# A change to a kernel

A Trainium2 kernel in raw Bass for eight cores. Each change is traced through the code before it is run; then its result is given, and at the end why.

## The inputs

From the reference program:

~~~python
kernel_name = 'mk_seq_postln_d1_jaxref_1024_7f197d'
~~~

The reference program's inputs, by name, type and shape, before any split over the cores:

~~~text
L0_attn_x: float32 [8, 2048, 1024]
L0_attn_W_qkv: float32 [3072, 1024]
L0_attn_b_qkv: float32 [3072]
L0_attn_W_gate: float32 [1024, 1024]
L0_attn_b_gate: float32 [1024]
L0_ffn_wqkv: float32 [2, 1024, 1536]
L0_ffn_q_scale: float32 [2, 64]
L0_ffn_k_scale: float32 [2, 64]
L0_ffn_wo: float32 [2, 512, 1024]
L0_ffn_ln_g: float32 [2, 1024]
L0_ffn_ln_b: float32 [2, 1024]
L0_ffn_w1: float32 [2, 1024, 5460]
L0_ffn_b1: float32 [2, 5460]
L0_ffn_w2: float32 [2, 2730, 1024]
L0_ffn_b2: float32 [2, 1024]
~~~

## The kernel

This version passes the check below. Parts that the changes do not touch are left out, as marked.

~~~python
import numpy as np
import ml_dtypes
from contextlib import ExitStack
import concourse.bass as bass
import concourse.mybir as mybir
from concourse.alu_op_type import AluOpType as OP
from concourse.bass_utils import run_bass_kernel_spmd
F32 = mybir.dt.float32
BF16 = mybir.dt.bfloat16
FP16 = mybir.dt.float16
AX = mybir.AxisListType
AF = mybir.ActivationFunctionType
BB = ml_dtypes.bfloat16
T, D, DJ = 2048, 1024, 8
NB, BT = 4, 512
XW = 16 + BT
HEADS, DH, INNER = 8, 64, 512
WIN = 512
HID = 2730
NPC = 22
TAIL = HID - 21 * 128
QK_SCALE = 8.0
NSTEP = 8
NSLOT = 5
NLOAD = 19
C_K, C_V, C_G, C_Q = 0, 8, 16, 24
C_L, C_LW = 32, 70
O_B1A, O_B1G, O_B2, O_LG, O_LB, O_KS, O_QS = 0, 22, 44, 52, 60, 68, 69
N_VEC = C_L + 2 * C_LW
SEM_NAMES = (
# ... lines 31 to 33 left out
    "k_sb", "kv", "cum", "carry", "t1", "g_lin", "g_exp", "g_ln", "gate", "gated", "s_sum",
    "l_sq", "l_m2", "l_var", "l_ln", "l_rs", "l_mr", "l_mul", "l_ap", "h_mul", "h_ap", "hn", "halo",
    "x1_st0", "x1_st1", "x1_st2", "x1_st3",
    "z_sq", "ss_ln", "rn", "zn", "rot_a", "rot_b", "roped", "v_sb",
# ... lines 38 to 41 left out
def weave(main, side, lo=0.0, hi=1.0):
    out, n, k = [], len(main), 0
    for i, p in enumerate(main):
        out.append(p)
        f = ((i + 1) / n - lo) / (hi - lo)
        upto = len(side) if i == n - 1 else max(0, min(len(side), int(round(f * len(side)))))
        out += side[k:upto]
        k = max(k, upto)
    return out
def a0_pieces(b, m0=0, m1=DJ, split=False):
    return [(k, b, m, x) for m in range(m0, m1) for x in "GKVQ"
            for k in (("a0h", "a0") if split else ("a0",))]
def ln_stats(kind, i):
    out = [("lq", kind, i, 0)]
    for j in range(DJ):
        if j + 1 < DJ:
            out.append(("lq", kind, i, j + 1))
        out.append(("lst", kind, i, j))
    return out + [("lch", kind, i)]
# ... lines 61 to 78 left out
    def spread(u, share):
        nonlocal k
        at = u + share if u < 16 else 16 + 1.6 * share if u == 16 else 17.6 + 0.4 * share
        upto = int(len(fill) * at / 18 + 1e-6)
        out.extend(fill[k:upto])
        k = max(k, upto)
# ... lines 85 to 106 left out
def w1_pieces(n):
    return [("w1", n, c, x) for c in range(NPC - 1) for x in "ga"] + [("w1", n, NPC - 1, "t")]
def w2_pieces(n):
    return [("w2", n, dc, pc) for dc in range(DJ) for pc in range(NPC)]
# ... lines 111 to 164 left out
class Prog:
    def __init__(self, nc):
        self.nc = nc
        self.st = ExitStack()
        self.order = build_order()
        self._number()
        self._declare_dram()
        self._alloc()
        self.S = {n: self.st.enter_context(nc.semaphore(n)) for n in SEM_NAMES}
    def _number(self):
        self.F, self.RB, self.SQ = {}, {}, {}
        self.LQ, self.LAP, self.HC, self.NAP = {}, {}, {}, {}
        self.AI = {}
        filled = sq = lq = ap = halo = hap = 0
        self.HAP = {}
        attn = False
        banks, opened = [0, 1, 2], set()
        for p in self.order:
# ... lines 183 to 205 left out
            if k in ("lq", "qk"):
                self.SQ[p] = sq % 4
                sq += 1
            if k == "lch":
                self.LQ[p[1:]] = lq
                self.LAP[p[1:]] = ap
                self.HAP[p[1:]] = hap
# ... lines 213 to 228 left out
        for p in self.order:
            if p[0] in ("lq", "lst"):
                self.LQ[p[1:3]] = self.LQ[p[1], p[2]]
    def _declare_dram(self):
        nc = self.nc
        def inp(name, shape, dt=F32):
            return nc.dram_tensor(name, shape, dt, kind="ExternalInput").ap()
# ... lines 236 to 248 left out
        self.dout = nc.dram_tensor("outT", [D, T], F32, kind="ExternalOutput").ap()
        self.dx1 = nc.dram_tensor("x1h", [NB, 128, DJ * BT], BF16, kind="Internal").ap()
    def sb(self, name, cols, dtype=BF16):
        return self.st.enter_context(self.nc.sbuf_tensor(name, [128, cols], dtype))
    def _alloc(self):
# ... lines 254 to 261 left out
        self.TAB = self.sb("TAB", 4 * BT, FP16)
        self.SQB = self.sb("SQB", 4 * BT)
        self.RN = self.sb("RN", 2 * BT, F32)
        self.ZN = self.sb("ZN", 2 * BT, FP16)
        self.RA = self.sb("RA", 2 * BT, FP16)
        self.RBT = self.sb("RBT", BT, FP16)
        self.P = self.sb("P", 2 * 1280)
        self.PT = self.sb("PT", 2 * 1280)
        self.MASK = self.sb("MASK", 256)
        self.NM = self.sb("NM", 4, F32)
        self.DEN = self.sb("DEN", 4, F32)
        self.RC = self.sb("RC", 2, F32)
        self.V1 = self.sb("V1", BT, F32)
        self.R = self.sb("R", BT, F32)
        self.MR = self.sb("MR", BT, F32)
        self.RH, self.MRH = (self.R[:].bitcast(BF16)[:, BT * k:BT * (k + 1)] for k in range(2))
        self.TMP = self.sb("TMP", 2 * BT, F32)
        self.SB = self.sb("SB", DJ * BT)
        self.OB = self.SB[:].bitcast(F32)
        self.HN = self.sb("HN", DJ * BT)
        self.GT = self.sb("GT", 2 * BT)
        self.X1 = self.sb("X1", DJ * BT)
        f = self.X1[:].bitcast(F32)
        self.KV, self.CS, self.E = f[:, 0:512], f[:, 512:1024], f[:, 1024:1536]
        self.T1, self.T2 = self.X1[:, 3072:3584], self.X1[:, 3584:4096]
        self.KB, self.GS = self.GT[:, 0:512], self.GT[:, 512:1024]
        self.VEC = self.sb("VEC", N_VEC, F32)
        self.GB = self.sb("GB", 8, F32)
        self.QS = self.sb("QS", 2, F32)
        self.CAR = self.sb("CAR", 8, F32)
        self.CST = self.sb("CST", 4, F32)
        self.ONEM = self.sb("ONEM", 128)
        self.BD = self.sb("BD", 128)
        self.EYE = self.sb("EYE", 128)
        self.SW = self.sb("SW", 128, FP16)
        ps = self.st.enter_context(self.nc.psum_tensor("pR", [128, 3 * 512], F32))
        self.pS = self.st.enter_context(self.nc.psum_tensor("pS", [128, 2048], F32))
        self.pO = self.st.enter_context(self.nc.psum_tensor("pO", [128, 512], F32))
        self.ring = [ps[:, 512 * k:512 * (k + 1)] for k in range(3)]
        self.pT = ps[:, 1024:1536].bitcast(BF16)
        self.XTv = self.XT[:].rearrange("p (j b n) -> p j b n", j=DJ, b=NB)
    def x(self, j, b, shift=0):
        o = (j * NB + b) * XW + 16 - shift
        return self.XT[:, o:o + BT]
    def xs(self, j, b):
        return self.x(j, b, 1 if j >= 4 else 0)
    def xj(self, j0, j1, b, shift=0):
        return self.XTv[:, j0:j1, b, 16 - shift:XW - shift]
    def zbuf(self, t, c):
        return t[:, BT * (c % 2):BT * (c % 2 + 1)]
    def slot(self, i):
        return self.WA[:, 4096 * (i % NSLOT):4096 * (i % NSLOT + 1)]
    def hg(self, c):
        o = 4096 * NSLOT + 512 * c
        return self.WA[:, o:o + 512]
    def sbank(self, k):
        return self.pS[:, 512 * k:512 * (k + 1)]
    def vec(self, l, o):
        c = C_L + C_LW * l + o
        return self.VEC[:, c:c + 1]
    def kt(self, g, slot, lo, hi):
        o = (g * 2 + slot) * BT
        return self.KT[:, o + lo:o + hi]
    def asum(self, b):
        return self.HN if b == 1 else self.SB
    def lsrc(self, kind, i, j):
        if kind == "A":
            return self.asum(i)[:, BT * j:BT * (j + 1)]
        if kind == "F":
            return self.xs(j, i % NB)
        return self.x(j, i)
    @staticmethod
    def window(n, t):
        return (4 - t if n % NB else 0), t + 1
    def pe(self, e):
        S, F = self.S, self.F
        free = [None, None, None]
        halved = None
        n_sc = n_zn = n_ss = n_ro = n_ln = n_ot = 0
        for p in self.order:
            k = p[0]
# ... lines 343 to 346 left out
                bank = self.ring[r]
            if k in ("a0", "a0h"):
                _, b, m, x = p
                i = self.AI[b, m]
                r = self.RB[p[1:]]
                bank = self.ring[r]
                rest = k == "a0" and halved == p[1:]
                if not rest:
                    if free[r]:
                        e.wait_ge(S[free[r][0]], free[r][1])
                    if m == 0 and x == "G":
                        e.wait_ge(S[f"x_in{b}"], 16)
                    if b == 0 and x == "G":
                        e.wait_ge(S[f"wa_in{m}"], 16)
                    if b == 0 and m == 0 and x in "KQ":
                        e.wait_ge(S["wa_kv0" if x == "K" else "wa_q0"], 16)
                w0 = 4096 * m + 1024 * "KVGQ".index(x)
                for j in range(4 if rest else 0, 4 if k == "a0h" else DJ):
                    if b == 0 and m == 0 and x == "G" and j == 4:
                        e.wait_ge(S["x_in0b"], 16)
                    ins = e.matmul(bank, self.WA[:, w0 + 128 * j:w0 + 128 * (j + 1)], self.x(j, b),
                                   start=(j == 0), stop=(j == DJ - 1))
                if k == "a0h":
                    halved = p[1:]
                else:
                    ins.then_inc(S["filled"], 1)
                    free[r] = ({"K": "k_sb", "V": "kv", "G": "g_lin", "Q": "t1"}[x], i + 1)
            elif k == "lst":
                _, kind, i, j = p
                q = self.LQ[kind, i]
                if j == 0:
                    e.wait_ge(S["const_in"], 80)
                    if n_sc:
                        e.wait_ge(S["p_exp"], 2 * n_sc)
                    if n_zn:
                        e.wait_ge(S["zn"], n_zn)
                        e.wait_ge(S["ss_ln"], n_ss)
                    if q:
                        e.wait_ge(S["l_mr"], q)
                e.wait_ge(S["l_sq"], 8 * q + j + 1)
                sq = self.SQ["lq", kind, i, j]
                e.matmul(self.sbank(2), self.ONEM[:], self.lsrc(kind, i, j),
                         start=(j == 0), stop=(j == DJ - 1))
                e.matmul(self.sbank(3), self.ONEM[:], self.SQB[:, BT * sq:BT * (sq + 1)],
                         start=(j == 0), stop=(j == DJ - 1)).then_inc(S["filled"], 1)
                n_ln = q + 1
            elif k == "qk":
                _, n, c = p
                l, b = n // NB, n % NB
                if c == 0:
                    if l == 0:
                        e.wait_ge(S["l_ap"], self.NAP["lap", b, 3])
                        e.wait_ge(S["wqkv_in"], 48)
                        e.wait_ge(S["prep"], 6)
                        if b:
                            e.wait_ge(S["halo"], self.HC["x1", b])
                    else:
                        e.wait_ge(S["x3"], 8 * (b + 1))
                        e.wait_ge(S["wqkv_in"], 96)
                        if b:
                            e.wait_ge(S["halo"], self.HC["x3", b])
                    if n_sc:
                        e.wait_ge(S["p_exp"], 2 * n_sc)
                if c == 2 and n_ln:
                    e.wait_ge(S["l_mr"], n_ln)
                if c >= 3:
                    e.wait_ge(S["zn"], 8 * n + c - 2)
                elif n:
                    e.wait_ge(S["zn"], 8 * n)
                for j in range(DJ):
                    o = 1024 * c + 128 * j
                    ins = e.matmul(self.sbank(c % 3), self.WQKV[:, o:o + 128], self.xs(j, b),
                                   start=(j == 0), stop=(j == DJ - 1))
                ins.then_inc(S["filled"], 1)
            elif k == "ss":
                _, n, c = p
                e.wait_ge(S["z_sq"], 8 * n + c + 1)
                if c == 0:
                    if n_ln:
                        e.wait_ge(S["l_mr"], n_ln)
                if n_ss:
                    e.wait_ge(S["ss_ln"], n_ss)
                q = self.SQ["qk", n, c]
                e.matmul(self.sbank(3), self.BD[:], self.SQB[:, BT * q:BT * (q + 1)],
                         start=True, stop=True).then_inc(S["filled"], 1)
                n_ss += 1
            elif k == "ro":
                n_ro += 1
            elif k == "zs":
                _, n, c = p
                e.wait_ge(S["zn"], 8 * n + c + 1)
                if n_ro:
                    e.wait_ge(S["rot_b"], n_ro)
                if c == 0 and n_ot:
                    e.wait_ge(S["o_sb"], n_ot)
                e.matmul(self.pO[:], self.SW[:], self.zbuf(self.ZN, c),
                         start=True, stop=True).then_inc(S["filled"], 1)
                n_zn += 1
            elif k == "v":
                _, n, t = p
                b = n % NB
                for j in range(DJ):
                    ins = e.matmul(bank, self.xs(j, b)[:, 128 * t:128 * (t + 1)],
                                   self.WQKV[:, 8192 + 512 * j:8192 + 512 * (j + 1)],
                                   start=(j == 0), stop=(j == DJ - 1))
                ins.then_inc(S["filled"], 1)
                free[r] = ("v_sb", 4 * n + t + 1)
            elif k == "sc":
                _, n, u = p
                g, t = u // 4, u % 4
                before, own = self.window(n, t)
                last = before + own - 1
                cuts = sorted({0, before, last, last + 1} | ({1} if before else set())
                              | ({4} if last >= 4 else set()))
                parts = [(1 - n % 2, 128 * (t + a), 128 * (t + z), 128 * a) if a < before else
                         (n % 2, 128 * (a - before), 128 * (z - before), 128 * a)
                         for a, z in zip(cuts, cuts[1:])]
                edges = [(0, 0)] if before else []
                edges.append((128, 128 * last))
                for hd in range(2):
                    if u == 0:
                        e.wait_ge(S["zn"], 8 * n + 8)
                        if hd:
                            e.wait_ge(S["ss_ln"], 8 * n + 8)
                    if hd and n_ln:
                        e.wait_ge(S["l_mr"], n_ln)
                    if n_sc:
                        e.wait_ge(S["p_exp"], 2 * n_sc - 1 + hd)
                    for m0, o in edges:
                        e.matmul(self.pS[:, 1024 * hd + o:1024 * hd + o + 128], self.EYE[:],
                                 self.MASK[:, m0:m0 + 128], start=True, stop=False)
                if t == 0:
                    e.wait_ge(S["roped"], 8 * n + 2 * g + 2)
                for i, (kslot, lo, hi, o) in enumerate(parts):
                    ends = i == len(parts) - 1 or parts[i + 1][3] // 512 > o // 512
                    for hd in range(2):
                        h = slice(64 * hd, 64 * hd + 64)
                        ins = e.matmul(self.pS[:, 1024 * hd + o:1024 * hd + o + hi - lo],
                                       self.QT[h, BT * g + 128 * t:BT * g + 128 * (t + 1)],
                                       self.kt(g, kslot, lo, hi)[h, :], start=False, stop=ends)
                ins.then_inc(S["filled"], 1)
                n_sc += 1
            elif k == "tp":
                _, n, u, hd = p
                U = 16 * n + u
                w = 128 * sum(self.window(n, u % 4))
                e.wait_ge(S["p_norm"], 2 * U + hd + 1)
                for c in range(w // 128):
                    o = 1280 * (U % 2) + w * hd + 128 * c
                    ins = e.transpose(self.pT[:, 128 * c:128 * (c + 1)], self.P[:, o:o + 128],
                                      self.EYE[:])
                ins.then_inc(S["filled"], 1)
                free[2] = ("pt_b" if hd else "pt_a", U + 1)
            elif k == "av":
                _, n, u = p
                g, t = u // 4, u % 4
                U = 16 * n + u
                if u < 4:
                    e.wait_ge(S["v_sb"], 4 * n + t + 1)
                if t == 0:
                    if n_ot:
                        e.wait_ge(S["o_sb"], n_ot)
                    e.wait_ge(S["rot_b"], n_ro)
                e.wait_ge(S["pt_a"], U + 1)
# ... lines 511 to 566 left out
    def act(self, e):
        S, F = self.S, self.F
# ... lines 569 to 571 left out
        for p in self.order:
# ... lines 573 to 580 left out
            elif k == "a0" and p[3] == "G":
                i = self.AI[p[1], p[2]]
                e.wait_ge(S["filled"], F[p])
                if i:
                    e.wait_ge(S["gate"], i)
                e.activation(self.E, self.ring[self.RB[p[1:]]], AF.Relu,
                             bias=self.GB[:, p[2]:p[2] + 1]).then_inc(S["g_lin"], 1)
                e.wait_ge(S["g_lin"], i + 1)
                e.activation(self.E, self.E, AF.Exp, bias=self.CST[:, 0:1],
                             scale=-1.0).then_inc(S["g_exp"], 1)
                e.wait_ge(S["g_exp"], i + 1)
                e.activation(self.E, self.E, AF.Ln, bias=self.CST[:, 1:2]).then_inc(S["g_ln"], 1)
                e.wait_ge(S["g_ln"], i + 1)
                if i:
                    e.wait_ge(S["gated"], i)
                e.activation(self.GS, self.E, AF.Exp, scale=-1.0).then_inc(S["gate"], 1)
            elif k == "lq":
                _, kind, i, j = p
                q = self.LQ[kind, i]
                if kind == "A":
                    e.wait_ge(S["s_sum"], self.AI[i, j] + 1)
                elif kind == "F":
                    e.wait_ge(S["x2"], 8 * i + j + 1)
                    if j == 4 and i % NB:
                        e.wait_ge(S["halo"], self.HC["x2", i])
                else:
                    e.wait_ge(S["x3"], 8 * (NB + i) + j + 1)
                s = self.SQ[p]
                if sq_user[s]:
                    e.wait_ge(S["filled"], sq_user[s])
                e.activation(self.SQB[:, BT * s:BT * (s + 1)], self.lsrc(kind, i, j),
                             AF.Square).then_inc(S["l_sq"], 1)
                sq_user[s] = F["lst", kind, i, j]
            elif k == "lch":
                _, kind, i = p
                q = self.LQ[kind, i]
                e.wait_ge(S["filled"], F["lst", kind, i, DJ - 1])
                if q:
                    e.wait_ge(S["l_rs"], q)
                e.activation(self.V1[:], self.sbank(2), AF.Square).then_inc(S["l_m2"], 1)
                e.wait_ge(S["l_var"], q + 1)
                e.activation(self.V1[:], self.V1[:], AF.Ln).then_inc(S["l_ln"], 1)
                e.wait_ge(S["l_ln"], q + 1)
                if self.HAP[kind, i]:
                    e.wait_ge(S["h_ap"], self.HAP[kind, i])
                if self.LAP[kind, i]:
                    e.wait_ge(S["l_ap"], self.LAP[kind, i])
                e.activation(self.RH if kind == "F" else self.R[:], self.V1[:], AF.Exp,
                             scale=-0.5).then_inc(S["l_rs"], 1)
            elif k == "qk":
                _, n, c = p
                s = self.SQ[p]
                e.wait_ge(S["filled"], F[p])
                if sq_user[s]:
                    e.wait_ge(S["filled"], sq_user[s])
                e.activation(self.SQB[:, BT * s:BT * (s + 1)], self.sbank(c % 3),
                             AF.Square).then_inc(S["z_sq"], 1)
                sq_user[s] = F["ss", n, c]
            elif k == "ss":
                _, n, c = p
                m = 8 * n + c
                rn = self.RN[:, BT * (c % 2):BT * (c % 2 + 1)]
                e.wait_ge(S["filled"], F[p])
                if m >= 2:
                    e.wait_ge(S["zn"], m - 1)
                e.activation(rn, self.sbank(3), AF.Ln, bias=self.CST[:, 2:3]).then_inc(S["ss_ln"], 1)
                e.wait_ge(S["ss_ln"], m + 1)
                e.activation(rn, rn, AF.Exp, scale=-0.5).then_inc(S["rn"], 1)
            elif k == "v":
                _, n, t = p
                vt = 4 * (n % 2) + t
                e.wait_ge(S["filled"], F[p])
                e.copy(self.V[:, BT * vt:BT * (vt + 1)],
                       self.ring[self.RB[p]]).then_inc(S["v_sb"], 1)
            elif k == "sc":
                _, n, u = p
                U = 16 * n + u
                w = 128 * sum(self.window(n, u % 4))
                for hd in range(2):
                    cc = 2 * (U % 2) + hd
                    e.wait_ge(S["s_min"], 2 * U + hd + 1)
                    if hd == 0 and U >= 2:
                        e.wait_ge(S["filled"], F["tp", n, u - 2, 1] if u >= 2 else F["tp", n - 1, u + 14, 1])
                    e.activation(self.P[:, 1280 * (U % 2) + w * hd:1280 * (U % 2) + w * (hd + 1)],
                                 self.pS[:, 1024 * hd:1024 * hd + w], AF.Exp,
                                 bias=self.NM[:, cc:cc + 1], scale=-1.0,
                                 accum_out=self.DEN[:, cc:cc + 1]).then_inc(S["p_exp"], 1)
            elif k == "tp" and p[3] == 1:
                _, n, u, _ = p
                U = 16 * n + u
# ... lines 671 to 691 left out
    def dve(self, e):
        S, F = self.S, self.F
        halo = 0
        e.wait_ge(S["vec_in"], 16)
        e.tensor_scalar(self.GB[:], self.VEC[:, C_G:C_G + 8], 80.0, None,
                        op0=OP.add).then_inc(S["prep"], 1)
        for l in range(2):
            e.tensor_scalar_mul(self.QS[:, l:l + 1], self.vec(l, O_QS),
# ... lines 700 to 703 left out
        e.memset(self.XTv[:, 4:8, 0, 15:16], 0.0).then_inc(S["prep"], 1)
        e.wait_ge(S["prep"], 6)
        for p in self.order:
            k = p[0]
            if k == "a0" and p[3] == "V":
                _, b, m, _ = p
                i = self.AI[b, m]
                e.wait_ge(S["filled"], F[p])
                e.wait_ge(S["k_sb"], i + 1)
                if i:
                    e.wait_ge(S["cum"], i)
                e.scalar_tensor_tensor(self.KV, self.ring[self.RB[p[1:]]],
                                       self.VEC[:, C_V + m:C_V + m + 1], self.KB,
                                       op0=OP.add, op1=OP.mult).then_inc(S["kv"], 1)
                e.wait_ge(S["kv"], i + 1)
                if i:
                    e.wait_ge(S["t1"], i)
                if b:
                    e.wait_ge(S["carry"], self.AI[b - 1, m] + 1)
                e.tensor_tensor_scan(self.CS, self.CST[:, 1:2].broadcast_to((128, BT)), self.KV,
                                     self.CAR[:, m:m + 1] if b else 0.0,
                                     op0=OP.mult, op1=OP.add).then_inc(S["cum"], 1)
                e.wait_ge(S["cum"], i + 1)
                e.tensor_copy(self.CAR[:, m:m + 1], self.CS[:, BT - 1:BT]).then_inc(S["carry"], 1)
            elif k == "a0" and p[3] == "Q":
                _, b, m, _ = p
                i = self.AI[b, m]
                e.wait_ge(S["filled"], F[p])
                e.wait_ge(S["cum"], i + 1)
                if i:
                    e.wait_ge(S["gated"], i)
                e.scalar_tensor_tensor(self.T1, self.ring[self.RB[p[1:]]],
                                       self.VEC[:, C_Q + m:C_Q + m + 1], self.CS,
                                       op0=OP.add, op1=OP.mult).then_inc(S["t1"], 1)
            elif k == "lch":
                _, kind, i = p
                q = self.LQ[kind, i]
                e.wait_ge(S["l_m2"], q + 1)
                e.scalar_tensor_tensor(self.V1[:], self.sbank(3), 1e-5, self.V1[:],
                                       op0=OP.add, op1=OP.subtract).then_inc(S["l_var"], 1)
                e.wait_ge(S["l_rs"], q + 1)
                if self.HAP[kind, i]:
                    e.wait_ge(S["h_ap"], self.HAP[kind, i])
                if self.LAP[kind, i]:
                    e.wait_ge(S["l_ap"], self.LAP[kind, i])
                if kind == "F":
                    e.tensor_tensor(self.MRH, self.sbank(2), self.RH,
                                    op=OP.mult).then_inc(S["l_mr"], 1)
                else:
                    e.tensor_tensor(self.MR[:], self.sbank(2), self.R[:],
                                    op=OP.mult).then_inc(S["l_mr"], 1)
            elif k == "lap":
                _, b, jp = p
                a = self.NAP[p]
                tmp = self.TMP[:].rearrange("p (j n) -> p j n", j=2)
                if a > 1:
                    e.wait_ge(S["l_ap"], a - 1)
                e.tensor_tensor(tmp, self.asum(b)[:].rearrange("p (j n) -> p j n", j=DJ)[:, 2 * jp:2 * jp + 2, :],
                                self.R[:].unsqueeze(1).broadcast_to((128, 2, BT)),
                                op=OP.mult).then_inc(S["l_mul"], 1)
                e.wait_ge(S["l_mul"], a)
                e.wait_ge(S["l_mr"], self.LQ["A", b] + 1)
                e.tensor_tensor(self.xj(2 * jp, 2 * jp + 2, b), tmp,
                                self.MR[:].unsqueeze(1).broadcast_to((128, 2, BT)),
                                op=OP.subtract).then_inc(S["l_ap"], 1)
                if jp == 3 and b < NB - 1:
                    e.wait_ge(S["l_ap"], a)
                    e.tensor_copy(self.XTv[:, 4:8, b + 1, 15:16],
                                  self.XTv[:, 4:8, b, XW - 1:XW]).then_inc(S["halo"], 1)
                    halo += 1
            elif k == "hn":
                _, n, j, step = p
                l, b = n // NB, n % NB
                a = 8 * n + j + 1
                hj = self.HN[:, BT * j:BT * (j + 1)]
                if step == 0:
                    if n == 0:
                        e.wait_ge(S["l_ap"], self.NAP["lap", 1, 3])
                    else:
                        e.wait_ge(S["filled"], F["w1", n - 1, NPC - 1, "t"])
                    e.wait_ge(S["l_rs"], self.LQ["F", n] + 1)
                    e.wait_ge(S["x2"], 8 * n + 8)
                    if j >= 4 and b:
                        e.wait_ge(S["halo"], self.HC["x2", n])
                    e.tensor_tensor(hj, self.xs(j, b), self.RH, op=OP.mult).then_inc(S["h_mul"], 1)
                elif step == 1:
                    e.wait_ge(S["h_mul"], a)
                    e.wait_ge(S["l_mr"], self.LQ["F", n] + 1)
                    e.tensor_tensor(hj, hj, self.MRH, op=OP.subtract).then_inc(S["h_ap"], 1)
                else:
                    e.wait_ge(S["h_ap"], a)
                    e.tensor_scalar(hj, hj, self.vec(l, O_LG + j), self.vec(l, O_LB + j),
                                    op0=OP.mult, op1=OP.add).then_inc(S["hn"], 1)
            elif k == "zn":
                _, n, c = p
                l, m = n // NB, 8 * n + c
                e.wait_ge(S["rn"], m + 1)
                zn, ra = self.zbuf(self.ZN, c), self.zbuf(self.RA, c)
                if m >= 2:
                    e.wait_ge(S["roped"], m - 1)
                scale = self.vec(l, O_KS) if c % 2 == 0 else self.QS[:, l:l + 1]
                e.scalar_tensor_tensor(zn, self.sbank(c % 3), scale,
                                       self.RN[:, BT * (c % 2):BT * (c % 2 + 1)],
                                       op0=OP.mult, op1=OP.mult).then_inc(S["zn"], 1)
                e.wait_ge(S["zn"], m + 1)
                if c == 0:
                    e.wait_ge(S["tab_in"], 16 * (n + 1))
                o = BT * (2 if c % 2 == 0 else 0)
                e.tensor_tensor(ra, zn, self.TAB[:, o:o + BT],
                                op=OP.mult).then_inc(S["rot_a"], 1)
            elif k == "ro":
                _, n, c = p
                m = 8 * n + c
                g = c // 2
                o = BT * (3 if c % 2 == 0 else 1)
                e.wait_ge(S["filled"], F["zs", n, c])
                if m:
                    e.wait_ge(S["roped"], m)
                e.tensor_tensor(self.RBT[:], self.pO[:], self.TAB[:, o:o + BT],
                                op=OP.mult).then_inc(S["rot_b"], 1)
                e.wait_ge(S["rot_a"], m + 1)
                e.wait_ge(S["rot_b"], m + 1)
                dst = self.kt(g, n % 2, 0, BT) if c % 2 == 0 else self.QT[:, BT * g:BT * (g + 1)]
                e.tensor_tensor(dst, self.zbuf(self.RA, c), self.RBT[:], op=OP.add).then_inc(S["roped"], 1)
            elif k == "sc":
                _, n, u = p
                U = 16 * n + u
                w = 128 * sum(self.window(n, u % 4))
                for hd in range(2):
# ... lines 833 to 835 left out
                    if hd == 0 and U >= 2:
                        e.wait_ge(S["p_exp"], 2 * U - 2)
                    e.tensor_reduce(self.NM[:, cc:cc + 1], self.pS[:, 1024 * hd:1024 * hd + w],
                                    axis=AX.X, op=OP.min).then_inc(S["s_min"], 1)
            elif k == "nm":
                _, n, u = p
                U = 16 * n + u
# ... lines 843 to 849 left out
                for hd in range(2):
                    o = 1280 * (U % 2) + w * hd
                    e.tensor_scalar(self.P[:, o:o + w], self.P[:, o:o + w], self.RC[:, hd:hd + 1],
                                    None, op0=OP.mult).then_inc(S["p_norm"], 1)
            elif k == "tp" and p[3] == 0:
                _, n, u, _ = p
                U = 16 * n + u
# ... lines 857 to 860 left out
            elif k == "wo":
# ... lines 862 to 874 left out
                e.tensor_tensor(self.x(m, b), self.ring[self.RB[p]], self.x(m, b),
                                op=OP.add).then_inc(S["x2"], 1)
            elif k == "hal":
                _, n = p
# ... lines 879 to 892 left out
            elif k == "w1" and p[3] != "g":
                _, n, c, x = p
                m = NPC * n + c
                wd = 128 if x == "a" else TAIL
                g0 = BT * (m % 2)
                e.wait_ge(S["filled"], F[p])
                e.wait_ge(S["gelu"], m + 1)
                e.scalar_tensor_tensor(self.hg(c)[0:wd, :], self.ring[self.RB[p]][0:wd, :],
                                       self.vec(n // NB, O_B1A + c)[0:wd, :],
                                       self.GT[0:wd, g0:g0 + BT],
                                       op0=OP.add, op1=OP.mult).then_inc(S["hg"], 1)
            elif k == "w2" and p[3] == NPC - 1:
                _, n, dc, _ = p
                b = n % NB
                e.wait_ge(S["filled"], F[p])
                if dc == 0:
                    e.wait_ge(S["x2"], 8 * n + 8)
                    if n >= NB:
                        e.wait_ge(S["y_add"], 2 * b + 2)
                    if b < NB - 1:
                        e.wait_ge(S["halo"], self.HC["x2", n + 1])
                xt = self.x(dc, b)
                e.scalar_tensor_tensor(xt, self.ring[self.RB[p[:3]]], self.vec(n // NB, O_B2 + dc), xt,
                                       op0=OP.add, op1=OP.add).then_inc(S["x3"], 1)
            elif k == "yadd":
                _, b, h = p
                if h == 0:
                    e.wait_ge(S["h_ap"], 8 * (NB + b) + 8)
                    e.wait_ge(S["x1_ld"], 16 * (b + 1))
                    if b < NB - 1:
                        e.wait_ge(S["halo"], self.HC["x2", NB + b + 1])
                xv = self.xj(4 * h, 4 * h + 4, b)
                e.tensor_tensor(xv, xv, self.X1[:, 2048 * h:2048 * (h + 1)].rearrange(
                    "p (j n) -> p j n", j=4), op=OP.add).then_inc(S["y_add"], 1)
            elif k == "yap":
                _, b, j = p
                a = self.NAP[p]
                u = 2 * b + j // 4
                for jj in ((0, 1) if j == 0 else (j + 1,) if j + 1 < DJ else ()):
                    e.wait_ge(S["l_ap"], a - 1)
                    e.tensor_tensor(self.TMP[:, BT * (jj % 2):BT * (jj % 2 + 1)], self.x(jj, b),
                                    self.R[:], op=OP.mult).then_inc(S["l_mul"], 1)
                e.wait_ge(S["l_mul"], a)
                e.wait_ge(S["l_mr"], self.LQ["Y", b] + 1)
                if u:
                    e.wait_ge(S[f"out_st{j % 4}"], 16 * u)
                e.tensor_tensor(self.OB[:, BT * (j % 4):BT * (j % 4 + 1)],
                                self.TMP[:, BT * (j % 2):BT * (j % 2 + 1)], self.MR[:],
                                op=OP.subtract).then_inc(S["l_ap"], 1)
    def pool(self, e):
        S, F = self.S, self.F
        def x_load(b):
            e.dma_start(out=self.xj(0, DJ, b),
                        in_=self.dx[b].rearrange("p (j n) -> p j n", j=DJ)).then_inc(S[f"x_in{b}"], 16)
        def wqkv_load(l):
            for c in range(3):
                e.dma_start(out=self.WQKV[:, 4096 * c:4096 * (c + 1)],
                            in_=self.dwqkv[l][:, 4096 * c:4096 * (c + 1)]).then_inc(S["wqkv_in"], 16)
        def slot_load(i):
            n, q = i // NLOAD, i % NLOAD
            l, sem = n // NB, S[f"slot_in{i % NSLOT}"]
            if q < 11:
                w = 4096 if q < 10 else 3072
                e.dma_start(out=self.slot(i)[:, 0:w], in_=self.dw1[l, q][:, 0:w]).then_inc(sem, 16)
            else:
                e.dma_start(out=self.slot(i)[:, 0:128 * NPC],
                            in_=self.dw2[l, q - 11]).then_inc(sem, 16)
        def wa_load(m, lo, hi, sem):
            e.dma_start(out=self.WA[:, 4096 * m + lo:4096 * m + hi],
                        in_=self.dwa[m][:, lo:hi]).then_inc(S[sem], 16)
        wa_load(0, 2048, 3072, "wa_in0")
        for j0, sem in ((0, "x_in0"), (4, "x_in0b")):
            e.dma_start(out=self.xj(j0, j0 + 4, 0),
                        in_=self.dx[0][:, BT * j0:BT * (j0 + 4)].rearrange(
                            "p (j n) -> p j n", j=4)).then_inc(S[sem], 16)
        wa_load(0, 0, 2048, "wa_kv0")
        wa_load(0, 3072, 4096, "wa_q0")
        x_load(1)
        for m in range(1, 8):
            wa_load(m, 0, 4096, f"wa_in{m}")
        wqkv_load(0)
        x_load(2)
        x_load(3)
        e.dma_start(out=self.WO[:], in_=self.dwo[0]).then_inc(S["wo_in"], 16)
        for p in self.order:
            k = p[0]
            if k == "a0" and p[3] == "Q":
# ... lines 980 to 983 left out
                if i:
                    e.wait_ge(S["s_sum"], i)
                e.tensor_tensor(self.T2, self.T1, self.GS, op=OP.mult).then_inc(S["gated"], 1)
                e.wait_ge(S["gated"], i + 1)
                if b > 1:
                    e.wait_ge(S["l_ap"], self.NAP["lap", 2 * b - 4, m // 2])
                e.tensor_tensor(self.asum(b)[:, BT * m:BT * (m + 1)], self.T2, self.x(m, b),
                                op=OP.add).then_inc(S["s_sum"], 1)
                if b == NB - 1 and m < NSLOT:
                    e.wait_ge(S["filled"], F[p])
# ... lines 994 to 1010 left out
    def sp(self, e):
        S = self.S
        def x1_load(b):
            e.dma_start(out=self.X1[:], in_=self.dx1[b]).then_inc(S["x1_ld"], 16)
        e.dma_start(out=self.VEC[:], in_=self.dvec).then_inc(S["vec_in"], 16)
        e.dma_start(out=self.ONEM[:], in_=self.dones).then_inc(S["const_in"], 16)
        e.dma_start(out=self.BD[:], in_=self.dbd).then_inc(S["const_in"], 16)
        e.dma_start(out=self.EYE[:], in_=self.deye).then_inc(S["const_in"], 16)
# ... lines 1019 to 1049 left out
    def build(self):
        with self.nc.Block() as blk:
            blk.sync(self.sp)
            blk.gpsimd(self.pool)
            blk.tensor(self.pe)
            blk.vector(self.dve)
            blk.scalar(self.act)
        self.st.close()
def make_consts():
# ... lines 1059 to 1073 left out
    power = (tt - T // 2) / (WIN // 2)
    scale = np.concatenate([base[None, :] ** power[:, None]] * 2, axis=1)
    sgn = np.where(np.arange(DH) < 32, -1.0, 1.0)
    cs, sn = np.cos(freqs), np.sin(freqs) * sgn
    tabs = np.stack([cs * scale, sn * scale, cs / scale, sn / scale])
    tabs = np.concatenate([tabs, tabs], axis=2).transpose(2, 0, 1)
    c["rope"] = np.ascontiguousarray(
        tabs.reshape(128, 4, NB, BT).transpose(2, 0, 1, 3).reshape(NB, 128, 4 * BT)).astype(np.float16)
    return c
def build_and_run(in_maps):
    nc = bass.Bass("TRN2", target_bir_lowering=False, dynamic_dma_scratch_size=8192)
    Prog(nc).build()
    return run_bass_kernel_spmd(nc, in_maps, core_ids=list(range(len(in_maps))))
def make_in_maps(L0_attn_x, L0_attn_W_qkv, L0_attn_b_qkv, L0_attn_W_gate, L0_attn_b_gate,
# ... lines 1088 to 1119 left out
    for l in range(2):
# ... lines 1121 to 1128 left out
        v[:, O_KS] = np.tile(np.asarray(L0_ffn_k_scale)[l], 2)
        v[:, O_QS] = np.tile(np.asarray(L0_ffn_q_scale)[l], 2)
# ... lines 1131 to 1135 left out
def kernel(**inputs):
    in_maps = make_in_maps(**inputs)
    res = build_and_run(in_maps)
    return np.stack([np.asarray(r["outT"]).T for r in res.results])
~~~

## The check

Each version is built for the chip and then run in the instruction-level simulator with its race detector on. The run must end, and the outputs must be finite and agree with the reference within bounds. A version can fail by a data race, a semaphore race, a deadlock, NaN or inf, wrong values, a read of memory that it has not written, or a refusal by the build. The simulator fills memory that was never written with NaN and refuses most reads of bytes that still belong to an earlier tile.

## Change 1, to the kernel above

~~~diff
--- before.py
+++ after.py
@@ -297,6 +297,7 @@
         ps = self.st.enter_context(self.nc.psum_tensor("pR", [128, 3 * 512], F32))
         self.pS = self.st.enter_context(self.nc.psum_tensor("pS", [128, 2048], F32))
         self.pO = self.st.enter_context(self.nc.psum_tensor("pO", [128, 512], F32))
+        self.MEAN, self.MSQ = self.pS[0:64, 1024:1536], self.pS[64:128, 1024:1536]
         self.ring = [ps[:, 512 * k:512 * (k + 1)] for k in range(3)]
         self.pT = ps[:, 1024:1536].bitcast(BF16)
         self.XTv = self.XT[:].rearrange("p (j b n) -> p j b n", j=DJ, b=NB)
@@ -382,12 +383,12 @@
                         e.wait_ge(S["zn"], n_zn)
                         e.wait_ge(S["ss_ln"], n_ss)
                     if q:
-                        e.wait_ge(S["l_mr"], q)
+                        e.wait_ge(S["l_mr"], 2 * q)
                 e.wait_ge(S["l_sq"], 8 * q + j + 1)
                 sq = self.SQ["lq", kind, i, j]
-                e.matmul(self.sbank(2), self.ONEM[:], self.lsrc(kind, i, j),
+                e.matmul(self.MEAN, self.ONEM[:, 0:64], self.lsrc(kind, i, j),
                          start=(j == 0), stop=(j == DJ - 1))
-                e.matmul(self.sbank(3), self.ONEM[:], self.SQB[:, BT * sq:BT * (sq + 1)],
+                e.matmul(self.MSQ, self.ONEM[:, 64:128], self.SQB[:, BT * sq:BT * (sq + 1)],
                          start=(j == 0), stop=(j == DJ - 1)).then_inc(S["filled"], 1)
                 n_ln = q + 1
             elif k == "qk":
@@ -408,7 +409,7 @@
                     if n_sc:
                         e.wait_ge(S["p_exp"], 2 * n_sc)
                 if c == 2 and n_ln:
-                    e.wait_ge(S["l_mr"], n_ln)
+                    e.wait_ge(S["l_mr"], 2 * n_ln)
                 if c >= 3:
                     e.wait_ge(S["zn"], 8 * n + c - 2)
                 elif n:
@@ -423,7 +424,7 @@
                 e.wait_ge(S["z_sq"], 8 * n + c + 1)
                 if c == 0:
                     if n_ln:
-                        e.wait_ge(S["l_mr"], n_ln)
+                        e.wait_ge(S["l_mr"], 2 * n_ln)
                 if n_ss:
                     e.wait_ge(S["ss_ln"], n_ss)
                 q = self.SQ["qk", n, c]
@@ -469,7 +470,7 @@
                         if hd:
                             e.wait_ge(S["ss_ln"], 8 * n + 8)
                     if hd and n_ln:
-                        e.wait_ge(S["l_mr"], n_ln)
+                        e.wait_ge(S["l_mr"], 2 * n_ln)
                     if n_sc:
                         e.wait_ge(S["p_exp"], 2 * n_sc - 1 + hd)
                     for m0, o in edges:
@@ -616,17 +617,19 @@
                 q = self.LQ[kind, i]
                 e.wait_ge(S["filled"], F["lst", kind, i, DJ - 1])
                 if q:
-                    e.wait_ge(S["l_rs"], q)
-                e.activation(self.V1[:], self.sbank(2), AF.Square).then_inc(S["l_m2"], 1)
+                    e.wait_ge(S["l_rs"], 2 * q)
+                v = self.V1[64:128, :]
+                e.activation(v, self.MEAN, AF.Square).then_inc(S["l_m2"], 1)
                 e.wait_ge(S["l_var"], q + 1)
-                e.activation(self.V1[:], self.V1[:], AF.Ln).then_inc(S["l_ln"], 1)
+                e.activation(v, v, AF.Ln).then_inc(S["l_ln"], 1)
                 e.wait_ge(S["l_ln"], q + 1)
                 if self.HAP[kind, i]:
                     e.wait_ge(S["h_ap"], self.HAP[kind, i])
                 if self.LAP[kind, i]:
                     e.wait_ge(S["l_ap"], self.LAP[kind, i])
-                e.activation(self.RH if kind == "F" else self.R[:], self.V1[:], AF.Exp,
-                             scale=-0.5).then_inc(S["l_rs"], 1)
+                r = self.RH if kind == "F" else self.R[:]
+                for h in (0, 64):
+                    e.activation(r[h:h + 64, :], v, AF.Exp, scale=-0.5).then_inc(S["l_rs"], 1)
             elif k == "qk":
                 _, n, c = p
                 s = self.SQ[p]
@@ -739,18 +742,17 @@
                 _, kind, i = p
                 q = self.LQ[kind, i]
                 e.wait_ge(S["l_m2"], q + 1)
-                e.scalar_tensor_tensor(self.V1[:], self.sbank(3), 1e-5, self.V1[:],
+                v = self.V1[64:128, :]
+                e.scalar_tensor_tensor(v, self.MSQ, 1e-5, v,
                                        op0=OP.add, op1=OP.subtract).then_inc(S["l_var"], 1)
-                e.wait_ge(S["l_rs"], q + 1)
+                e.wait_ge(S["l_rs"], 2 * q + 1)
                 if self.HAP[kind, i]:
                     e.wait_ge(S["h_ap"], self.HAP[kind, i])
                 if self.LAP[kind, i]:
                     e.wait_ge(S["l_ap"], self.LAP[kind, i])
-                if kind == "F":
-                    e.tensor_tensor(self.MRH, self.sbank(2), self.RH,
-                                    op=OP.mult).then_inc(S["l_mr"], 1)
-                else:
-                    e.tensor_tensor(self.MR[:], self.sbank(2), self.R[:],
+                r, mr = (self.RH, self.MRH) if kind == "F" else (self.R[:], self.MR[:])
+                for h in (0, 64):
+                    e.tensor_tensor(mr[h:h + 64, :], self.MEAN, r[0:64, :],
                                     op=OP.mult).then_inc(S["l_mr"], 1)
             elif k == "lap":
                 _, b, jp = p
@@ -762,7 +764,7 @@
                                 self.R[:].unsqueeze(1).broadcast_to((128, 2, BT)),
                                 op=OP.mult).then_inc(S["l_mul"], 1)
                 e.wait_ge(S["l_mul"], a)
-                e.wait_ge(S["l_mr"], self.LQ["A", b] + 1)
+                e.wait_ge(S["l_mr"], 2 * self.LQ["A", b] + 2)
                 e.tensor_tensor(self.xj(2 * jp, 2 * jp + 2, b), tmp,
                                 self.MR[:].unsqueeze(1).broadcast_to((128, 2, BT)),
                                 op=OP.subtract).then_inc(S["l_ap"], 1)
@@ -781,14 +783,14 @@
                         e.wait_ge(S["l_ap"], self.NAP["lap", 1, 3])
                     else:
                         e.wait_ge(S["filled"], F["w1", n - 1, NPC - 1, "t"])
-                    e.wait_ge(S["l_rs"], self.LQ["F", n] + 1)
+                    e.wait_ge(S["l_rs"], 2 * self.LQ["F", n] + 2)
                     e.wait_ge(S["x2"], 8 * n + 8)
                     if j >= 4 and b:
                         e.wait_ge(S["halo"], self.HC["x2", n])
                     e.tensor_tensor(hj, self.xs(j, b), self.RH, op=OP.mult).then_inc(S["h_mul"], 1)
                 elif step == 1:
                     e.wait_ge(S["h_mul"], a)
-                    e.wait_ge(S["l_mr"], self.LQ["F", n] + 1)
+                    e.wait_ge(S["l_mr"], 2 * self.LQ["F", n] + 2)
                     e.tensor_tensor(hj, hj, self.MRH, op=OP.subtract).then_inc(S["h_ap"], 1)
                 else:
                     e.wait_ge(S["h_ap"], a)
@@ -933,7 +935,7 @@
                     e.tensor_tensor(self.TMP[:, BT * (jj % 2):BT * (jj % 2 + 1)], self.x(jj, b),
                                     self.R[:], op=OP.mult).then_inc(S["l_mul"], 1)
                 e.wait_ge(S["l_mul"], a)
-                e.wait_ge(S["l_mr"], self.LQ["Y", b] + 1)
+                e.wait_ge(S["l_mr"], 2 * self.LQ["Y", b] + 2)
                 if u:
                     e.wait_ge(S[f"out_st{j % 4}"], 16 * u)
                 e.tensor_tensor(self.OB[:, BT * (j % 4):BT * (j % 4 + 1)],
~~~

### Trace

1. The hunks, in order.
- `_alloc`: `MEAN` = pS columns 1024:1536 (the third 2 KiB bank of pS) on partitions 0-63; `MSQ` = same bank, partitions 64-127.
- `pe` `lst`: the two matmuls now write `MEAN` and `MSQ` with 64-column slices of `ONEM`; the `l_mr` wait becomes 2q.
- `pe` `qk`, `ss`, `sc`: `l_mr` waits become `2 * n_ln`.
- `act` `lch`: works on `V1[64:128]`; two Exp halves write `r[0:64]` and `r[64:128]`, `l_rs` +2 per norm.
- `dve` `lch`: variance on partitions 64-127; wait `l_rs` at `2 * q + 1`; two products, `l_mr` +2.
- `lap`, `hn`, `yap`: `l_mr` waits become 2·LQ+2; in `hn` the `l_rs` wait also becomes 2·LQ+2.

2. Are the new matmuls legal? The stationary operand is 128 rows by 64 columns, the moving operand is 128 by 512, and each output is 64 partitions by 512 fp32, which is one bank. Outputs start at partitions 0 and 64, legal column positions. Every partition of the product holds the same reduction provided `ONEM` is uniform; the contents of `make_consts` are left out, but both old statistics were already read as the same value on all partitions. Legal.

3. Do two open accumulation groups in one bank destroy each other? Trip j=0 issues `MEAN` with start, then `MSQ` with start; j=1..7 accumulate. The Trainium skill's PSUM page says a first matmul clears written-bits over the bank times only the 32-partition quadrants written. Quadrants 0-1 and 2-3 are disjoint, so the second start leaves the first group's bits alone. Sums survive through j=7.

4. Bank conflicts. ACT squares `MEAN` after `filled` reaches `F["lst", kind, i, 7]`; DVE reads `MSQ` after `l_m2` ≥ q+1. DVE then reads `MEAN` twice, after `l_rs`. The next `lst` waits `l_mr` ≥ 2q, that is, both products of all q earlier norms. With q=1 the value is 2; with q=2 it is 4. `qk` at c == 2, which reuses this bank, and `sc` with hd = 1 wait `2 * n_ln`. These close the bank's reuse.

5. Partition placement. ACT reads `MEAN` at 0-63 and writes V1 at 64-127; the DVE variance op has PSUM input and SBUF input both at 64 and output at 64. Products read `MEAN` and `r[0:64, :]`, both at partition 0, and write at 0, then 64. No DVE instruction has two SBUF inputs in different quadrants, and starts are multiples of 32. Only V1's upper half is ever read, and `l_m2` orders its write first. Nothing unwritten is read.

6. Counts of `l_rs`. Norm q=0: the first Exp brings 1, the second 2. DVE `lch` waits 2·0+1 = 1. Norm q=1: ACT waits for 2 before overwriting V1; the increments give 3 and 4; DVE waits 3. Each threshold can be reached, and a single engine makes the increments, so there is no circular wait: ACT needs `l_var` (DVE, after `l_m2`), and DVE needs only the first Exp.

7. Is the DVE wait for only the first half enough inside `lch`? Both products read `r[0:64, :]`, written by the first Exp. `mr[64:128]` takes its factor from the lower half as well. So within `lch` the reads are covered by 2q+1. The second half of r, partitions 64-127, remains possibly in flight when `lch` ends on DVE.

8. Who next reads r[64:128], and with what wait?
- `hn` step 0: `e.wait_ge(S["l_rs"], 2 * self.LQ["F", n] + 2)` precedes its read of `RH`. Covered.
- `lap`: the printed waits before the first `tensor_tensor` are `if a > 1: e.wait_ge(S["l_ap"], a - 1)`, and that instruction reads `self.R[:]` broadcast over all 128 partitions. The `l_mr` wait at 2·LQ+2 comes after it, for the subtract.
- `yap`: for `jj` in (0, 1) the only wait is `l_ap` ≥ a-1, then a product with `self.R[:]`, all 128 partitions.

9. Does any of those waits imply the second Exp? `l_ap` and `l_mul` are raised by DVE itself. `l_mr` is raised by DVE products whose own requirement on ACT was `l_rs` ≥ 2q+1. Before the change, the single `l_rs` wait in `lch` covered the entire R for everything later on DVE; halved, it now covers only partitions 0-63. ACT's queue being in order starts the second Exp after the first but says nothing about DVE's read. So R[64:128] is written by ACT and read by DVE with no edge between them.

10. Could an intervening piece close it? `build_order` is partly left out, so a woven DVE piece between `lch` and `lap` may wait on later ACT work, for instance `k_sb` or `gate`-dependent counts. For the Y norms the same would have to hold between `("lch", "Y", b)` and `yap`; at the last block, b=3, no later norm or layer remains to supply ACT work. The printed code of `yap` supplies no such wait itself.

11. Timing: two 512-element fp32 DVE products precede the read, so the second Exp may well have landed. Values could therefore come out right, yet the race detector looks for an order, which timing does not give.

12. Reverse direction: ACT overwrites R only after `l_ap` ≥ `LAP` and `h_ap` ≥ `HAP`, which still follow DVE's reads of the previous norm. That side holds.

13. Weighing: PSUM sharing, counts and operand placement close. What remains is the unordered read of R[64:128] in `lap`, first at norm A, block 0, and again in `yap`; it is expected to be reported as a data race, ahead of any wrong value. Only an unseen intermediate wait at every such place could hide it.

Verdict before the run: it fails with a data race (chance of passing: 8 in 100).

### Result

The version failed with a data race.

~~~text
RaceCondition: Single-core race (core 0)
READ(R) without proper synchronization with prior op WRITE(R) which is Activation instruction #77, but this READ is only synchronized with Activation instructions through #76.
Prior Instruction I-18432 : ACT Activation out=[dt.float32@R_set+32768:[[512, 64], [1, 512]]] in=[dt.float32@V1_set+32768:[[512, 64], [1, 512]], 0, -0.5, 0] func=ActivationFunctionType.Exp  update:S[l_rs]++1
Current Instruction I-13879 : DVE TensorTensor out=[dt.float32@TMP_set:[[1024, 128], [1, 1024]]] in=[dt.bfloat16@SB_set:[[4096, 128], [1, 1024]], dt.float32@R_set:[[512, 128], [0, 2], [1, 512]]] op=AluOpType.mult  update:S[l_mul]++1
~~~

## Trying a fix

Steps 8 and 9 already found it. The ACT Exp writing `R_set+32768` (64 rows of 512, so `r[64:128]`) is instruction #77; the DVE product into `TMP` reads 128 rows of `R`, ordered only through #76. The `dve` `lch` wait must count both halves, which also covers `yap`.

~~~diff
--- before.py
+++ after.py
@@ -746,5 +746,5 @@
                 e.scalar_tensor_tensor(v, self.MSQ, 1e-5, v,
                                        op0=OP.add, op1=OP.subtract).then_inc(S["l_var"], 1)
-                e.wait_ge(S["l_rs"], 2 * q + 1)
+                e.wait_ge(S["l_rs"], 2 * q + 2)
                 if self.HAP[kind, i]:
                     e.wait_ge(S["h_ap"], self.HAP[kind, i])
~~~

Two Exps per norm bring `l_rs` to 2q+2, so every later DVE read in `lap` and `yap` follows both. ACT issues the second Exp without needing any DVE product, so no circular wait appears. The next norm's increments need a later `l_var`. The remaining risk is a left-out wait on `l_mr` or `l_rs` that still uses the old count, or wrong statistics from the shared bank; both look unlikely. Chance of passing: 90 in 100.

The patched version passed the check.

The run confirms that waiting for 2q+2 in `lch` satisfies the check; the patched version was not run on a chip. It cures the fault for `lap` and `yap` by one real order and keeps the change. It gives up a possible overlap: the two products read only `r[0:64, :]`, yet now wait for the second Exp too. So the `lch` wait did not have to be the one to count both halves: a wait for `l_rs` at 2·LQ+2 before the first product in `lap` and in `yap`, as `hn` step 0 has, would order the same reads. The risk that the forecast put on left-out waits did not show in this run.

## Why change 1 failed

The rule comes from the code and the message bears it out: a wait does not cover a later increment that it does not count. Before the change one Exp wrote all of R, and `e.wait_ge(S["l_rs"], q + 1)` in `lch` protected each later DVE read.

On a chip the hazard is real: the Trainium skill's architecture overview says engines run in parallel and synchronize only through semaphores.

The trace in hindsight. The forecast was right. Steps 8 and 9 decided it, and they hold.

Step 10 rested on the left-out `build_order`; the message settles for `lap` that no unseen wait supplied the order. It does not name `yap`, the second place claimed. The printed waits leave that read unordered, though left-out woven pieces might order it; the patched version closes it in any case, since the `lch` wait comes before it on the same engine. Step 11's guess about timing stays not run.

To carry over. When one semaphore-raising write is split into two, check that every later reader of what the second write fills is ordered after it, including readers that relied on an earlier wait on the same engine. The order may come from the reader's own wait, from an earlier wait on its engine that counts the second write, or through another engine that was itself ordered after that write.
